# Ordering of the packed FFN weight and scale loads before the Vector engine's weight decode

A Trainium2 kernel in raw Bass, reviewed for correctness before it was run.

## The reference

~~~python
import numpy as np
import jax
import jax.numpy as jnp
def _softmax(x, axis=-1):
    return jax.nn.softmax(x, axis=axis)
def _gelu(x):
    return jax.nn.gelu(x, approximate=True)
def _silu(x):
    return jax.nn.silu(x)
def _sigmoid(x):
    return jax.nn.sigmoid(x)
def _layernorm(x, axis=-1, eps=1e-05):
    m = jnp.mean(x, axis=axis, keepdims=True)
    v = jnp.var(x, axis=axis, keepdims=True)
    return (x - m) / jnp.sqrt(v + eps)
def _scatter_add(tgt, idx, src, axis=0):
    return tgt.at[idx].add(src)
def _segment_sum(src, seg, n):
    return jax.ops.segment_sum(src, seg, n)
kernel_name = 'mk_xattn_ffn_d1_seqx_r8_156796'
def setup_inputs(seed: int=0):
    np.random.seed(seed)
    _w = jnp.asarray
    def _rec_inputs():
        import jax
        import jax.numpy as jnp
        _rk = jax.random.key(seed)
        x = -0.0003929 + 0.9999 * jax.random.normal(jax.random.fold_in(_rk, 1), (8, 128, 256), jnp.float32)
        _lenS = 128 - jax.random.randint(jax.random.fold_in(_rk, 7), (8,), 0, max(1, 128 // 4) + 1, jnp.int32)
        _lenS2 = 128 - jax.random.randint(jax.random.fold_in(_rk, 8), (8,), 0, max(1, 128 // 4) + 1, jnp.int32)
        _ctx_1024P = jax.random.normal(jax.random.fold_in(_rk, 11), (8, 16, 128), jnp.float32)
        _ctx_1024c = jax.random.dirichlet(jax.random.fold_in(_rk, 511), 0.3 * jnp.ones((16,), jnp.float32), (8, 128))
        _ctx_1024t = jnp.einsum('bsk,bkd->bsd', _ctx_1024c, _ctx_1024P)
        _ctx_1024t = _ctx_1024t * jax.lax.rsqrt(jnp.mean(jnp.square(_ctx_1024t)) + 1e-12) * 0.953939
        ctx_1024 = 0.000227908 + 0.99994 * (_ctx_1024t + 0.3 * jax.random.normal(jax.random.fold_in(_rk, 611), (8, 128, 128), jnp.float32))
        return (x, ctx_1024)
    x, ctx_1024 = _rec_inputs()
    def _L0_xattn_setup():
        import jax, jax.numpy as jnp
        import numpy as np
        EPS = 1e-05
        def rmsnorm(x, g, eps=EPS):
            var = jnp.mean(jnp.square(x), axis=-1, keepdims=True)
            return x * jax.lax.rsqrt(var + eps) * g
        key = jax.random.key(seed)
        ks = jax.random.split(key, 8)
        B, Sq, Skv = (2, 512, 64)
        dim, cdim, H, D = (256, 128, 16, 128)
        inner = H * D
        s = lambda f: 1.0 / np.sqrt(f)
        return {'hidden_states': jax.random.normal(ks[0], (B, Sq, dim), jnp.float32), 'encoder_hidden_states': jax.random.normal(ks[1], (B, Skv, cdim), jnp.float32), 'Wq': jax.random.normal(ks[2], (dim, inner), jnp.float32) * s(dim), 'Wk': jax.random.normal(ks[3], (cdim, inner), jnp.float32) * s(cdim), 'Wv': jax.random.normal(ks[4], (cdim, inner), jnp.float32) * s(cdim), 'Wo': jax.random.normal(ks[5], (inner, dim), jnp.float32) * s(inner), 'gq': jnp.ones((D,), jnp.float32), 'gk': jnp.ones((D,), jnp.float32)}
    _L0_xattn_all = _L0_xattn_setup()
    _L0_xattn_in = {k: v for k, v in _L0_xattn_all.items() if k in ('Wq', 'Wk', 'Wv', 'Wo', 'gq', 'gk')}
    del _L0_xattn_all
    def _L0_ffn_setup():
        import jax, jax.numpy as jnp
        import numpy as np
        BLOCK_SIZE = 32
        HIDDEN_SIZE = 256
        MLP_DIM = 2048
        NVFP4_LUT = jnp.array([0.0, 0.5, 1.0, 1.5, 2.0, 3.0, 4.0, 6.0, 0.0, -0.5, -1.0, -1.5, -2.0, -3.0, -4.0, -6.0], dtype=jnp.float32)
        def dequant_nvfp4(W_packed, scales, block=BLOCK_SIZE):
            N = W_packed.shape[0]
            low = W_packed & 15
            high = W_packed >> 4 & 15
            idx = jnp.stack([low, high], axis=-1).reshape(N, -1)
            vals = NVFP4_LUT[idx]
            K = vals.shape[1]
            vals = vals.reshape(N, K // block, block) * scales[:, :, None]
            return vals.reshape(N, K)
        key = jax.random.key(seed)
        ks = jax.random.split(key, 7)
        x = jax.random.normal(ks[0], (4, 32, HIDDEN_SIZE), dtype=jnp.float32)
        gate_W_packed = jax.random.randint(ks[1], (MLP_DIM, HIDDEN_SIZE // 2), 0, 32, dtype=jnp.int32)
        gate_scales = jax.random.uniform(ks[2], (MLP_DIM, HIDDEN_SIZE // BLOCK_SIZE), dtype=jnp.float32) * 0.1 + 0.001
        up_W_packed = jax.random.randint(ks[3], (MLP_DIM, HIDDEN_SIZE // 2), 0, 32, dtype=jnp.int32)
        up_scales = jax.random.uniform(ks[4], (MLP_DIM, HIDDEN_SIZE // BLOCK_SIZE), dtype=jnp.float32) * 0.1 + 0.001
        down_W_packed = jax.random.randint(ks[5], (HIDDEN_SIZE, MLP_DIM // 2), 0, 32, dtype=jnp.int32)
        down_scales = jax.random.uniform(ks[6], (HIDDEN_SIZE, MLP_DIM // BLOCK_SIZE), dtype=jnp.float32) * 0.1 + 0.001
        return {'x': x, 'gate_W_packed': gate_W_packed, 'gate_scales': gate_scales, 'up_W_packed': up_W_packed, 'up_scales': up_scales, 'down_W_packed': down_W_packed, 'down_scales': down_scales}
    _L0_ffn_all = _L0_ffn_setup()
    _L0_ffn_in = {k: v for k, v in _L0_ffn_all.items() if k in ('gate_W_packed', 'gate_scales', 'up_W_packed', 'up_scales', 'down_W_packed', 'down_scales')}
    del _L0_ffn_all
    return {'x': x, 'ctx_1024': ctx_1024, 'L0_xattn_Wq': _L0_xattn_in['Wq'], 'L0_xattn_Wk': _L0_xattn_in['Wk'], 'L0_xattn_Wv': _L0_xattn_in['Wv'], 'L0_xattn_Wo': _L0_xattn_in['Wo'], 'L0_xattn_gq': _L0_xattn_in['gq'], 'L0_xattn_gk': _L0_xattn_in['gk'], 'L0_ffn_gate_W_packed': _L0_ffn_in['gate_W_packed'], 'L0_ffn_gate_scales': _L0_ffn_in['gate_scales'], 'L0_ffn_up_W_packed': _L0_ffn_in['up_W_packed'], 'L0_ffn_up_scales': _L0_ffn_in['up_scales'], 'L0_ffn_down_W_packed': _L0_ffn_in['down_W_packed'], 'L0_ffn_down_scales': _L0_ffn_in['down_scales']}
def reference(x, ctx_1024, L0_xattn_Wq, L0_xattn_Wk, L0_xattn_Wv, L0_xattn_Wo, L0_xattn_gq, L0_xattn_gk, L0_ffn_gate_W_packed, L0_ffn_gate_scales, L0_ffn_up_W_packed, L0_ffn_up_scales, L0_ffn_down_W_packed, L0_ffn_down_scales):
    import jax
    import jax.numpy as jnp
    def _L0_xattn_ref(hidden_states, encoder_hidden_states, Wq, Wk, Wv, Wo, gq, gk):
        import jax, jax.numpy as jnp
        import numpy as np
        EPS = 1e-05
        def rmsnorm(x, g, eps=EPS):
            var = jnp.mean(jnp.square(x), axis=-1, keepdims=True)
            return x * jax.lax.rsqrt(var + eps) * g
        B, Sq, _ = hidden_states.shape
        Skv = encoder_hidden_states.shape[1]
        D = gq.shape[0]
        H = Wq.shape[1] // D
        scale = 1.0 / np.sqrt(D)
        q = (hidden_states @ Wq).reshape(B, Sq, H, D)
        k = (encoder_hidden_states @ Wk).reshape(B, Skv, H, D)
        v = (encoder_hidden_states @ Wv).reshape(B, Skv, H, D)
        q = rmsnorm(q, gq)
        k = rmsnorm(k, gk)
        scores = jnp.einsum('bqhd,bkhd->bhqk', q, k) * scale
        attn = jax.nn.softmax(scores, axis=-1)
        out = jnp.einsum('bhqk,bkhd->bqhd', attn, v)
        out = out.reshape(B, Sq, H * D)
        return out @ Wo
    def _L0_ffn_ref(x, gate_W_packed, gate_scales, up_W_packed, up_scales, down_W_packed, down_scales):
        import jax, jax.numpy as jnp
        import numpy as np
        BLOCK_SIZE = 32
        HIDDEN_SIZE = 256
        MLP_DIM = 2048
        NVFP4_LUT = jnp.array([0.0, 0.5, 1.0, 1.5, 2.0, 3.0, 4.0, 6.0, 0.0, -0.5, -1.0, -1.5, -2.0, -3.0, -4.0, -6.0], dtype=jnp.float32)
        def dequant_nvfp4(W_packed, scales, block=BLOCK_SIZE):
            N = W_packed.shape[0]
            low = W_packed & 15
            high = W_packed >> 4 & 15
            idx = jnp.stack([low, high], axis=-1).reshape(N, -1)
            vals = NVFP4_LUT[idx]
            K = vals.shape[1]
            vals = vals.reshape(N, K // block, block) * scales[:, :, None]
            return vals.reshape(N, K)
        B, S, H = x.shape
        xt = x.reshape(B * S, H)
        Wg = dequant_nvfp4(gate_W_packed, gate_scales)
        Wu = dequant_nvfp4(up_W_packed, up_scales)
        Wd = dequant_nvfp4(down_W_packed, down_scales)
        gate = jnp.einsum('th,nh->tn', xt, Wg)
        up = jnp.einsum('th,nh->tn', xt, Wu)
        gelu = jnp.tanh(0.7978845608028654 * (gate + 0.044715 * gate ** 3)) * gate * 0.5 + gate * 0.5
        inter = gelu * up
        out = jnp.einsum('tn,hn->th', inter, Wd)
        return out.reshape(B, S, H)
    x = x + _L0_xattn_ref(_layernorm(x, axis=-1), ctx_1024, L0_xattn_Wq, L0_xattn_Wk, L0_xattn_Wv, L0_xattn_Wo, L0_xattn_gq, L0_xattn_gk)
    x = x + _L0_ffn_ref(_layernorm(x, axis=-1), L0_ffn_gate_W_packed, L0_ffn_gate_scales, L0_ffn_up_W_packed, L0_ffn_up_scales, L0_ffn_down_W_packed, L0_ffn_down_scales)
    return x
_drawn_inputs = setup_inputs
def setup_inputs(seed=0):
    import zlib
    import numpy as np
    out = dict(_drawn_inputs(seed))
    spreads = {'L0_xattn_gq': (1.0, 0.2), 'L0_xattn_gk': (1.0, 0.2)}
    factors = {}
    for name, (base, spread) in spreads.items():
        noise = np.random.default_rng([zlib.crc32(name.encode()), seed]).standard_normal(out[name].shape)
        drawn = base * np.exp(spread * noise) if base else spread * noise
        out[name] = jnp.asarray(drawn.astype(out[name].dtype))
    for name, factor in factors.items():
        out[name] = (out[name] * factor).astype(out[name].dtype)
    return out
~~~

## The kernel before

This version failed with a data race:

~~~text
RaceCondition: Single-core race (core 0)
READ(stage) without proper synchronization with prior op WRITE(stage) that updates codes_in to 16, but this READ only waited on codes_in >= 0. The prior op is SDMA packets on HWDGE queue of SP (qSPDynamicHW) engines 0,1,2,3,4,5,6,7,8,9,10,11,12,13,14,15 (#10 on engine 0).
Prior Instruction I-63 :  SP DMACopy wait:S[w_lo]>=8 out=[dt.int32@stage_set:[[12288, 128], [1, 6144]]] in=[dt.int32@packed_set:[[6144, 128], [1, 6144]]] queue=qSPDynamicHW mode=Copy oob_is_err=True cce_op=AluOpType.bypass single_packet=False ant_dge_precooked=True  update:S[codes_in]+=16
Current Instruction I-1044 : DVE TensorCopy out=[dt.uint16@k_ring_set+3072:[[4096, 128], [1, 768]]] in=[dt.uint16@stage_set:[[24576, 128], [2, 768]]]  update:S[dve_self]++1
~~~

~~~python
from contextlib import ExitStack
import concourse.bass as bass
from concourse import mybir
from concourse.alu_op_type import AluOpType as ALU
ACT = mybir.ActivationFunctionType
AX_X = mybir.AxisListType.X
F32 = mybir.dt.float32
F16 = mybir.dt.float16
BF16 = mybir.dt.bfloat16
I32 = mybir.dt.int32
U16 = mybir.dt.uint16
P = 128
B, T, DIM = 8, 128, 256
CD = 128
H, D = 16, 128
INNER = H * D
MLP = 2048
BLK = 32
KD = DIM // P
HG = 4
NG = H // HG
NS = B * NG
CH = MLP // (2 * P)
HT = 512
EPS = 1e-5
S_X = 2.0 ** 8
S_W = 2.0 ** 10
S_C = 2.0 ** 7
S_M = 2.0 ** 10
S_Q = 2.0 ** 6
S_K = 2.0 ** 8
S_P = 2.0 ** 10
S_U = 2.0 ** 7
S_F = 2.0 ** 5
S_I = 2.0 ** 3
FP4_BIAS = 2.0 ** 14
def part(view, n, shape):
    names = "abcd"[:len(shape)]
    sizes = dict(zip(names, shape))
    return view[:, 0:n].rearrange(f"p ({' '.join(names)}) -> p {' '.join(names)}", **sizes)
def need(eng, sem, value):
    if not isinstance(value, int) or value > 0:
        eng.wait_ge(sem, value)
def xattn_ffn(nc, x, ctx, ctx_t, wq, wk, wv_t, wo, gq, gk, packed, scales, out):
    with ExitStack() as stack:
        def sb(name, shape, dt):
            return stack.enter_context(nc.sbuf_tensor(name, shape, dt))
        def sem(name):
            return stack.enter_context(nc.semaphore(name))
        bank = [stack.enter_context(nc.psum_tensor(f"bank{i}", [P, 512], F32)) for i in range(8)]
        x_sb = sb("x_sb", [P, B, DIM], F32)
        xt_hi = sb("xt_hi", [P, KD, B * T], F16)
        xt_lo = sb("xt_lo", [P, KD, B * T], F16)
        wq_hi = sb("wq_hi", [P, KD, INNER], F16)
        wq_lo = sb("wq_lo", [P, KD, INNER], F16)
        wk_hi = sb("wk_hi", [P, INNER], F16)
        wk_lo = sb("wk_lo", [P, INNER], F16)
        ct_hi = sb("ct_hi", [P, B * T], F16)
        ct_lo = sb("ct_lo", [P, B * T], F16)
        cx_hi = sb("cx_hi", [P, B * CD], F16)
        cx_lo = sb("cx_lo", [P, B * CD], F16)
        m_hi = sb("m_hi", [P, H, DIM], F16)
        m_lo = sb("m_lo", [P, H, DIM], F16)
        ident = sb("ident", [P, P], F32)
        ones = sb("ones", [P, 1], F32)
        mhalf = sb("mhalf", [P, B], F32)
        gains = sb("gains", [P, 3], F32)
        NF = CH * 3 * DIM
        stage = sb("stage", [P, 2 * NF], F32)
        wq_f = part(stage[:, 0:4096], 4096, (KD, INNER))
        wk_f = stage[:, 4096:6144]
        wv_f = stage[:, 6144:8192]
        wo_f = stage[:, 8192:12288]
        codes = stage[:, 0:NF].bitcast(I32)
        scale_f = stage[:, NF:2 * NF]
        ffn = sb("ffn", [P, 4 * NF], F16)
        wf_hi = ffn[:, 0:2 * NF]
        wf_lo = ffn[:, 2 * NF:4 * NF]
        xn1 = ffn[:, 0:4096].bitcast(F32)
        ct_f = ffn[:, 4096:6144].bitcast(F32)
        cx_f = ffn[:, 6144:8192].bitcast(F32)
        wv_hi, wv_lo = ffn[:, 8192:10240], ffn[:, 10240:12288]
        wo_hi, wo_lo = ffn[:, 12288:16384], ffn[:, 16384:20480]
        q_ring = sb("q_ring", [P, 2, 4, 512], F16)
        k_ring = sb("k_ring", [P, 2, 4, 512], F16)
        u_ring = sb("u_ring", [P, 2, 2, 512], F16)
        pt_ring = sb("pt_ring", [P, 2, 2, 512], F16)
        q_sq = sb("q_sq", [P, 512], F32)
        k_sq = sb("k_sq", [P, HG, T], F32)
        kn = sb("kn", [P, 2, 512], F32)
        prob = sb("prob", [P, 2, 512], F32)
        pn = sb("pn", [P, 2, 512], F32)
        kms = sb("kms", [P, 4, HG], F32)
        kss = sb("kss", [P, 4, HG], F32)
        k_rstd = sb("k_rstd", [P, 4, HG], F32)
        qms = sb("qms", [P, 4, HG], F32)
        q_rstd = sb("q_rstd", [P, 4, HG], F32)
        top = sb("top", [P, 4, HG], F32)
        neg_top = sb("neg_top", [P, 4, HG], F32)
        den = sb("den", [P, 4, HG], F32)
        rden = sb("rden", [P, 4, HG], F32)
        stats = sb("stats", [P, B, 6], F32)
        mean_var = sb("mean_var", [P, B, 2], F32)
        var_eps = sb("var_eps", [P, B], F32)
        rstd = sb("rstd", [P, B], F32)
        def flat(ring):
            return ring[:, :, :, :].rearrange("p a b n -> p (a b n)")
        xn2 = flat(q_ring).bitcast(F32)
        mag = part(flat(k_ring)[:, 0:1536], 1536, (2, 768))
        sgn = part(flat(k_ring)[:, 1536:3072], 1536, (2, 768))
        code16 = flat(k_ring)[:, 3072:3840].bitcast(U16)
        sc_hi = flat(u_ring)[:, 0:768].bitcast(BF16)
        sc_lo = flat(u_ring)[:, 768:1536]
        y = kn[:, :, :].rearrange("p a n -> p (a n)")
        x_in = [sem(f"x_in{i}") for i in range(2)]
        W_NAMES = ("wq0", "wq1", "ct", "wk", "wv", "wo0", "wo1", "cx")
        w_in = {n: sem(f"{n}_in") for n in W_NAMES}
        gains_in, codes_in = sem("gains_in"), sem("codes_in")
        out_done = sem("out_done")
        const_done, gain_done = sem("const_done"), sem("gain_done")
        dve_self = sem("dve_self")
        pool_self = sem("pool_self")
        w_hi, w_lo = sem("w_hi"), sem("w_lo")
        ln_var, ln_rstd, ln_norm = sem("ln_var"), sem("ln_rstd"), sem("ln_norm")
        ln_turned, ln_hi, ln_lo = sem("ln_turned"), sem("ln_hi"), sem("ln_lo")
        m_prod, m_hi_done, m_lo_done = sem("m_prod"), sem("m_hi_done"), sem("m_lo_done")
        k_proj, k_turned, q_proj, q_sumsq = sem("k_proj"), sem("k_turned"), sem("q_proj"), sem("q_sumsq")
        scores, p_turned, mixed, out_proj = sem("scores"), sem("p_turned"), sem("mixed"), sem("out_proj")
        k_squared, kt_hi, q_squared = sem("k_squared"), sem("kt_hi"), sem("q_squared")
        exps, pt_hi = sem("exps"), sem("pt_hi")
        k_summed, k_meansq, k_normed, kt_lo = sem("k_summed"), sem("k_meansq"), sem("k_normed"), sem("kt_lo")
        q_meansq, q_lo, topped, neg_topped = sem("q_meansq"), sem("q_lo"), sem("topped"), sem("neg_topped")
        rden_done, pt_lo, u_hi, u_lo = sem("rden_done"), sem("pt_lo"), sem("u_hi"), sem("u_lo")
        residual = sem("residual")
        k_rstd_done, q_rstd_done, p_normed = sem("k_rstd_done"), sem("q_rstd_done"), sem("p_normed")
        sc_hi_done, decoded = sem("sc_hi_done"), sem("decoded")
        gate_up, gelued, hidden, h_hi, h_lo = (sem(n) for n in ("gate_up", "gelued", "hidden", "h_hi", "h_lo"))
        down, y_done = sem("down"), sem("y_done")
        splits = [
            ("wq0", wq_f[:, 0, :], wq_hi[:, 0, :], wq_lo[:, 0, :], S_W),
            ("wq1", wq_f[:, 1, :], wq_hi[:, 1, :], wq_lo[:, 1, :], S_W),
            ("ct", ct_f, ct_hi[:, :], ct_lo[:, :], S_C),
            ("wk", wk_f, wk_hi[:, :], wk_lo[:, :], S_W),
            ("wv", wv_f, wv_hi, wv_lo, S_W),
            ("wo0", wo_f[:, 0:2048], wo_hi[:, 0:2048], wo_lo[:, 0:2048], S_W),
            ("wo1", wo_f[:, 2048:4096], wo_hi[:, 2048:4096], wo_lo[:, 2048:4096], S_W),
            ("cx", cx_f, cx_hi[:, :], cx_lo[:, :], S_C),
        ]
        MG = H // 2
        def valid(b, off):
            return not isinstance(b, int) or 0 <= NG * b + off < NS
        def steps(eng, step):
            for s in range(-3, NG):
                step(s // NG, s % NG)
            with eng.Fori(1, B - 1) as b:
                for g in range(NG):
                    step(b, g)
            for s in range(NS - NG, NS + 4):
                step(s // NG, s % NG)
        def chunks(eng, chunk):
            chunk(0, 0, True)
            with eng.Fori(1, CH - 1) as c:
                chunk(0, c, True)
            chunk(0, CH - 1, False)
            chunk(1, 0, False)
            with eng.Fori(1, CH) as c:
                chunk(1, c, False)
        block = stack.enter_context(nc.Block())
        @block.sync
        def _(sp):
            x_v = x.rearrange("(b t) n -> t b n", t=T)
            for i in range(2):
                sp.dma_start(x_sb[:, 4 * i:4 * i + 4, :], x_v[:, 4 * i:4 * i + 4, :]).then_inc(x_in[i], 16)
            sp.dma_start(wq_f[:, 0, :], wq[0:P, :]).then_inc(w_in["wq0"], 16)
            sp.dma_start(wq_f[:, 1, :], wq[P:2 * P, :]).then_inc(w_in["wq1"], 16)
            sp.dma_start(ct_f, ctx_t).then_inc(w_in["ct"], 16)
            sp.dma_start(wk_f, wk).then_inc(w_in["wk"], 16)
            sp.dma_start(wv_f, wv_t).then_inc(w_in["wv"], 16)
            wo_v = wo.rearrange("(h d) n -> d h n", d=D)
            for i in range(2):
                sp.dma_start(part(wo_f[:, 2048 * i:2048 * i + 2048], 2048, (8, DIM)),
                             wo_v[:, 8 * i:8 * i + 8, :]).then_inc(w_in[f"wo{i}"], 16)
            sp.dma_start(part(cx_f, 1024, (B, CD)), ctx.rearrange("(b t) c -> t b c", t=T)).then_inc(w_in["cx"], 16)
            sp.wait_ge(w_lo, len(splits))
            sp.dma_start(codes, packed).then_inc(codes_in, 16)
            for i in range(8):
                sp.dma_start(scale_f[16 * i:16 * i + 16, :],
                             scales[i:i + 1, :].broadcast_to([16, NF])).then_inc(codes_in, 16)
            out_v = out.rearrange("(b t) n -> t b n", t=T)
            for half in range(2):
                for i in range(4):
                    sp.wait_ge(y_done, 4 * half + i + 1)
                    sp.dma_start(out_v[:, 4 * half + i, :], y[:, DIM * i:DIM * i + DIM]).then_inc(out_done, 16)
            sp.wait_ge(out_done, 16 * B)
        @block.gpsimd
        def _(pool):
            nc.gpsimd.memset(ident[:, :], 0.0).then_inc(pool_self, 1)
            nc.gpsimd.memset(mhalf[:, :], -0.5).then_inc(pool_self, 1)
            nc.gpsimd.memset(ones[:, :], 1.0).then_inc(pool_self, 1)
            pool.wait_ge(pool_self, 3)
            nc.gpsimd.affine_select(out=ident[:, :], in_=ident[:, :], compare_op=ALU.not_equal, fill=1.0,
                                    base=0, pattern=[[-1, P]], channel_multiplier=1).then_inc(const_done, 1)
            def layer_norm(n):
                pool.wait_ge(ln_var, n)
                nc.gpsimd.tensor_tensor(rstd[:, :], var_eps[:, :], mhalf[:, :], ALU.pow).then_inc(ln_rstd, 1)
            layer_norm(1)
            def step(b, g):
                s = NG * b + g
                if valid(b, g - 1):
                    j, i, q = s - 1, (g - 1) % 2, (g - 1) % 4
                    need(pool, rden_done, j + 1)
                    need(pool, p_turned, j - 1)
                    nc.gpsimd.tensor_tensor(
                        pn[:, i, :].rearrange("p (h k) -> p h k", h=HG),
                        prob[:, i, :].rearrange("p (h k) -> p h k", h=HG),
                        rden[:, q, :].unsqueeze(2).broadcast_to([P, HG, T]), ALU.mult).then_inc(p_normed, 1)
                if valid(b, g + 1):
                    need(pool, q_meansq, s + 2)
                    nc.gpsimd.tensor_tensor(q_rstd[:, (g + 1) % 4, :], qms[:, (g + 1) % 4, :],
                                            mhalf[:, 0:HG], ALU.pow).then_inc(q_rstd_done, 1)
                if valid(b, g + 3):
                    need(pool, k_meansq, s + 4)
                    nc.gpsimd.tensor_tensor(k_rstd[:, (g + 3) % 4, :], kms[:, (g + 3) % 4, :],
                                            mhalf[:, 0:HG], ALU.pow).then_inc(k_rstd_done, 1)
            steps(pool, step)
            layer_norm(2)
        @block.scalar
        def _(act):
            act.dma_start(gains[:, 0:1], gq).then_inc(gains_in, 16)
            act.dma_start(gains[:, 1:2], gk).then_inc(gains_in, 16)
            def split(n):
                name, src, hi, lo, scale = splits[n]
                act.wait_ge(w_in[name], 16)
                nc.scalar.activation(hi, src, ACT.Copy, scale=scale).then_inc(w_hi, 1)
            def layer_norm(n):
                for i in range(4):
                    act.wait_ge(ln_turned, 4 * n + i + 1)
                    nc.scalar.activation(xt_hi[:, :, 256 * i:256 * i + 256],
                                         bank[i][:, :].rearrange("p (k t) -> p k t", k=KD),
                                         ACT.Copy, scale=S_X).then_inc(ln_hi, 1)
            for n in range(4):
                split(n)
            layer_norm(0)
            for n in range(4, len(splits)):
                split(n)
            for i in range(MG):
                act.wait_ge(m_prod, i + 1)
                nc.scalar.activation(m_hi[:, 2 * i:2 * i + 2, :],
                                     bank[4 + i % 4][:, :].rearrange("p (h n) -> p h n", h=2),
                                     ACT.Copy, scale=S_M / S_W ** 2).then_inc(m_hi_done, 1)
            act.wait_ge(gain_done, 1)
            def step(b, g):
                s = NG * b + g
                if valid(b, g - 2):
                    need(act, p_turned, s - 1)
                    nc.scalar.activation(pt_ring[:, 0, (g - 2) % 2, :], bank[2][:, :], ACT.Copy,
                                         scale=S_P).then_inc(pt_hi, 1)
                if valid(b, g):
                    need(act, neg_topped, s + 1)
                    need(act, p_normed, s - 1)
                    for i in range(HG):
                        ins = nc.scalar.activation(prob[:, g % 2, T * i:T * i + T],
                                                   bank[g % 2][:, T * i:T * i + T], ACT.Exp,
                                                   scale=q_rstd[:, g, i:i + 1], bias=neg_top[:, g, i:i + 1],
                                                   accum_out=den[:, g, i:i + 1])
                    ins.then_inc(exps, 1)
                if valid(b, g + 3):
                    need(act, k_proj, s + 4)
                    need(act, k_summed, s + 3)
                    nc.scalar.activation(k_sq[:, :, :].rearrange("p h d -> p (h d)"), bank[4][:, :],
                                         ACT.Square, scale=1.0 / (S_W * S_C)).then_inc(k_squared, 1)
                if valid(b, g + 2):
                    need(act, q_proj, s + 3)
                    nc.scalar.activation(q_ring[:, 0, (g + 2) % 4, :], bank[5][:, :], ACT.Copy,
                                         scale=gains[:, 2:3])
                    nc.scalar.activation(q_sq[:, :], bank[5][:, :], ACT.Square,
                                         scale=1.0 / (S_W * S_X)).then_inc(q_squared, 1)
                    need(act, k_turned, s + 3)
                    nc.scalar.activation(k_ring[:, 0, (g + 2) % 4, :], bank[2][:, :], ACT.Copy,
                                         scale=S_K).then_inc(kt_hi, 1)
            steps(act, step)
            layer_norm(1)
            def scale_hi(c):
                nc.scalar.activation(sc_hi, scale_f[:, bass.ds(c * 768, 768)], ACT.Copy,
                                     scale=S_F * FP4_BIAS).then_inc(sc_hi_done, 1)
            act.wait_ge(codes_in, 16 * 9)
            scale_hi(0)
            def chunk(half, c, decode):
                if decode:
                    need(act, decoded, c + 1)
                    scale_hi(c + 1)
                for i in range(2):
                    u = 2 * (CH * half + c) + i
                    need(act, gate_up, u + 1)
                    need(act, hidden, u - 1)
                    nc.scalar.activation(prob[:, i, :], bank[i][:, :], ACT.Gelu_apprx_tanh,
                                         scale=1.0 / (S_F * S_X)).then_inc(gelued, 1)
                    need(act, hidden, u + 1)
                    need(act, down, u - 1)
                    nc.scalar.activation(pt_ring[:, 0, i, :], pn[:, i, :], ACT.Copy).then_inc(h_hi, 1)
            chunks(act, chunk)
        @block.vector
        def _(dve):
            link_n = [0]
            def link(ins):
                link_n[0] += 1
                ins.then_inc(dve_self, 1)
                dve.wait_ge(dve_self, link_n[0])
            def layer_norm(n, xn):
                for i in range(B):
                    if n == 0 and i % 4 == 0:
                        dve.wait_ge(x_in[i // 4], 16)
                    ins = nc.vector.bn_stats(stats[:, i, :], x_sb[:, i, :])
                link(ins)
                for i in range(B):
                    ins = nc.vector.bn_aggr(mean_var[:, i, :], stats[:, i, :])
                link(ins)
                nc.vector.tensor_scalar(var_eps[:, :], mean_var[:, :, 1], EPS, None, ALU.add).then_inc(ln_var, 1)
                dve.wait_ge(ln_rstd, n + 1)
                for i in range(B):
                    nc.vector.tensor_scalar(xn[:, DIM * i:DIM * i + DIM], x_sb[:, i, :], mean_var[:, i, 0:1],
                                            rstd[:, i:i + 1], ALU.subtract, ALU.mult).then_inc(ln_norm, 1)
            def layer_norm_lo(n):
                for i in range(4):
                    dve.wait_ge(ln_hi, 4 * n + i + 1)
                    nc.vector.scalar_tensor_tensor(
                        out=xt_lo[:, :, 256 * i:256 * i + 256],
                        in0=bank[i][:, :].rearrange("p (k t) -> p k t", k=KD), scalar=S_X,
                        in1=xt_hi[:, :, 256 * i:256 * i + 256],
                        op0=ALU.mult, op1=ALU.subtract).then_inc(ln_lo, 1)
            def split(n):
                name, src, hi, lo, scale = splits[n]
                dve.wait_ge(w_hi, n + 1)
                nc.vector.scalar_tensor_tensor(out=lo, in0=src, scalar=scale, in1=hi, op0=ALU.mult,
                                               op1=ALU.subtract).then_inc(w_lo, 1)
            layer_norm(0, xn1)
            split(0)
            split(1)
            layer_norm_lo(0)
            for n in range(2, len(splits)):
                split(n)
            dve.wait_ge(gains_in, 32)
            nc.vector.scalar_tensor_tensor(out=gains[:, 2:3], in0=gains[:, 0:1], scalar=S_Q / (S_W * S_X),
                                           in1=gains[:, 1:2], op0=ALU.mult, op1=ALU.mult).then_inc(gain_done, 1)
            for i in range(MG):
                dve.wait_ge(m_hi_done, i + 1)
                nc.vector.scalar_tensor_tensor(
                    out=m_lo[:, 2 * i:2 * i + 2, :], in0=bank[4 + i % 4][:, :].rearrange("p (h n) -> p h n", h=2),
                    scalar=S_M / S_W ** 2, in1=m_hi[:, 2 * i:2 * i + 2, :], op0=ALU.mult,
                    op1=ALU.subtract).then_inc(m_lo_done, 1)
            q_c2 = (float(D) ** -0.5 / (S_Q * S_K)) ** 2
            k_c2 = (1.0 / (S_W * S_C)) ** 2
            def step(b, g):
                s = NG * b + g
                if valid(b, g):
                    need(dve, scores, s + 1)
                    nc.vector.reduce_max(top[:, g, :], bank[g % 2][:, :].rearrange("p (h k) -> p h k", h=HG),
                                         AX_X).then_inc(topped, 1)
                if valid(b, g - 1):
                    need(dve, exps, s)
                    nc.vector.reciprocal(rden[:, (g - 1) % 4, :], den[:, (g - 1) % 4, :]).then_inc(rden_done, 1)
                if valid(b, g):
                    need(dve, topped, s + 1)
                    need(dve, q_rstd_done, s + 1)
                    nc.vector.scalar_tensor_tensor(out=neg_top[:, g, :], in0=top[:, g, :], scalar=-1.0,
                                                   in1=q_rstd[:, g, :], op0=ALU.mult,
                                                   op1=ALU.mult).then_inc(neg_topped, 1)
                if valid(b, g - 2):
                    need(dve, pt_hi, s - 1)
                    i = (g - 2) % 2
                    nc.vector.scalar_tensor_tensor(out=pt_ring[:, 1, i, :], in0=bank[2][:, :], scalar=S_P,
                                                   in1=pt_ring[:, 0, i, :], op0=ALU.mult,
                                                   op1=ALU.subtract).then_inc(pt_lo, 1)
                if valid(b, g + 1):
                    need(dve, q_sumsq, s + 2)
                    nc.vector.tensor_scalar(qms[:, (g + 1) % 4, :], bank[7][:, 0:HG], 1.0 / (D * q_c2),
                                            EPS / q_c2, ALU.mult, ALU.add).then_inc(q_meansq, 1)
                if valid(b, g + 2):
                    need(dve, k_rstd_done, s + 3)
                    need(dve, k_turned, s + 1)
                    nc.vector.tensor_tensor(
                        kn[:, g % 2, :].rearrange("p (h d) -> p h d", h=HG),
                        bank[4][:, :].rearrange("p (h d) -> p h d", h=HG),
                        k_rstd[:, (g + 2) % 4, :].unsqueeze(2).broadcast_to([P, HG, D]),
                        ALU.mult).then_inc(k_normed, 1)
                if valid(b, g - 3):
                    i = (g - 3) % 2
                    need(dve, mixed, s - 2)
                    nc.vector.tensor_scalar(u_ring[:, 0, i, :], bank[3][:, :], S_U / (S_C * S_P), None,
                                            ALU.mult).then_inc(u_hi, 1)
                if valid(b, g + 3):
                    need(dve, k_squared, s + 4)
                    nc.vector.reduce_sum(kss[:, (g + 3) % 4, :], k_sq[:, :, :], AX_X).then_inc(k_summed, 1)
                if valid(b, g - 3):
                    need(dve, u_hi, s - 2)
                    nc.vector.scalar_tensor_tensor(out=u_ring[:, 1, i, :], in0=bank[3][:, :],
                                                   scalar=S_U / (S_C * S_P), in1=u_ring[:, 0, i, :],
                                                   op0=ALU.mult, op1=ALU.subtract).then_inc(u_lo, 1)
                if valid(b, g + 3):
                    need(dve, k_summed, s + 4)
                    nc.vector.tensor_scalar(kms[:, (g + 3) % 4, :], kss[:, (g + 3) % 4, :], 1.0 / (D * k_c2),
                                            EPS / k_c2, ALU.mult, ALU.add).then_inc(k_meansq, 1)
                if valid(b, g + 2):
                    i = (g + 2) % 4
                    need(dve, q_squared, s + 3)
                    nc.vector.scalar_tensor_tensor(out=q_ring[:, 1, i, :], in0=bank[5][:, :],
                                                   scalar=gains[:, 2:3], in1=q_ring[:, 0, i, :],
                                                   op0=ALU.mult, op1=ALU.subtract).then_inc(q_lo, 1)
                    need(dve, kt_hi, s + 3)
                    nc.vector.scalar_tensor_tensor(out=k_ring[:, 1, i, :], in0=bank[2][:, :], scalar=S_K,
                                                   in1=k_ring[:, 0, i, :], op0=ALU.mult,
                                                   op1=ALU.subtract).then_inc(kt_lo, 1)
                if g == 3 and valid(b, g - 4):
                    need(dve, out_proj, s - 3)
                    nc.vector.scalar_tensor_tensor(out=x_sb[:, b - 1, :], in0=bank[6][:, 0:DIM],
                                                   scalar=1.0 / (S_M * S_U), in1=x_sb[:, b - 1, :],
                                                   op0=ALU.mult, op1=ALU.add).then_inc(residual, 1)
            steps(dve, step)
            dve.wait_ge(residual, B)
            layer_norm(1, xn2)
            layer_norm_lo(1)
            def decode(c, n):
                def after(k, ins):
                    ins.then_inc(dve_self, 1)
                    dve.wait_ge(dve_self, n + k)
                low = codes[:, bass.ds(c * 768, 768)].bitcast(U16).rearrange("p (n two) -> p n two", two=2)
                after(1, nc.vector.tensor_copy(code16, low[:, :, 0]))
                mag_u, sgn_u = mag.bitcast(U16), sgn.bitcast(U16)
                nc.vector.tensor_scalar(mag_u[:, 0, :], code16, 0x07, 9, ALU.bitwise_and, ALU.logical_shift_left)
                nc.vector.tensor_scalar(sgn_u[:, 0, :], code16, 0x08, 12, ALU.bitwise_and, ALU.logical_shift_left)
                nc.vector.tensor_scalar(mag_u[:, 1, :], code16, 0x70, 5, ALU.bitwise_and, ALU.logical_shift_left)
                after(2, nc.vector.tensor_scalar(sgn_u[:, 1, :], code16, 0x80, 8, ALU.bitwise_and,
                                                 ALU.logical_shift_left))
                nc.vector.tensor_tensor(mag_u, mag_u, sgn_u, ALU.bitwise_or)
                need(dve, sc_hi_done, c + 1)
                after(3, nc.vector.scalar_tensor_tensor(out=sc_lo, in0=scale_f[:, bass.ds(c * 768, 768)],
                                                        scalar=S_F * FP4_BIAS, in1=sc_hi, op0=ALU.mult,
                                                        op1=ALU.subtract))
                for w, sc in ((wf_hi, sc_hi), (wf_lo, sc_lo)):
                    dst = w[:, bass.ds(c * 1536, 1536)].rearrange("p (two n) -> p two n", two=2)
                    ins = nc.vector.tensor_tensor(dst, mag, sc.unsqueeze(1).broadcast_to([P, 2, 768]), ALU.mult)
                ins.then_inc(decoded, 1)
            links = link_n[0]
            decode(0, links)
            def chunk(half, c, with_decode):
                for i in range(2):
                    u = 2 * (CH * half + c) + i
                    need(dve, gelued, u + 1)
                    nc.vector.scalar_tensor_tensor(out=pn[:, i, :], in0=bank[2 + i][:, :],
                                                   scalar=S_I / (S_F * S_X), in1=prob[:, i, :],
                                                   op0=ALU.mult, op1=ALU.mult).then_inc(hidden, 1)
                    if i == 0 and with_decode:
                        decode(c + 1, links + 3 * (c + 1))
                    need(dve, h_hi, u + 1)
                    nc.vector.tensor_tensor(pt_ring[:, 1, i, :], pn[:, i, :], pt_ring[:, 0, i, :],
                                            ALU.subtract).then_inc(h_lo, 1)
            def finish(half):
                for i in range(4):
                    dve.wait_ge(down, 2 * CH * (half + 1))
                    if half:
                        dve.wait_ge(out_done, 16 * (i + 1))
                    nc.vector.scalar_tensor_tensor(out=y[:, DIM * i:DIM * i + DIM], in0=bank[4 + i][:, 0:DIM],
                                                   scalar=1.0 / (S_F * S_I), in1=x_sb[:, 4 * half + i, :],
                                                   op0=ALU.mult, op1=ALU.add).then_inc(y_done, 1)
            chunk(0, 0, True)
            with dve.Fori(1, CH - 1) as c:
                chunk(0, c, True)
            chunk(0, CH - 1, False)
            finish(0)
            with dve.Fori(0, CH) as c:
                chunk(1, c, False)
            finish(1)
        @block.tensor
        def _(pe):
            def three(dst, a, b, first=True, last=True):
                (a_hi, a_lo), (b_hi, b_lo) = a, b
                nc.tensor.matmul(dst, a_hi, b_hi, start=first, stop=False)
                nc.tensor.matmul(dst, a_hi, b_lo, start=False, stop=False)
                return nc.tensor.matmul(dst, a_lo, b_hi, start=False, stop=last)
            def layer_norm(n, xn, step):
                for i in range(4):
                    pe.wait_ge(ln_norm, B * n + 2 * i + 2)
                    for k in range(KD):
                        for t in range(2):
                            row = xn[:, DIM * (2 * i + t):DIM * (2 * i + t) + DIM]
                            src = row[:, P * k:P * k + P] if step == 1 else \
                                row.rearrange("p (f two) -> p two f", two=2)[:, k, :]
                            ins = nc.tensor.transpose(bank[i][:, P * (2 * k + t):P * (2 * k + t) + P], src,
                                                      ident[:, :])
                    ins.then_inc(ln_turned, 1)
            pe.wait_ge(const_done, 1)
            layer_norm(0, xn1, 1)
            pe.wait_ge(w_lo, len(splits))
            for i in range(MG):
                if i >= 4:
                    pe.wait_ge(m_lo_done, i - 3)
                for t in range(2):
                    h = 2 * i + t
                    ins = three(bank[4 + i % 4][:, DIM * t:DIM * t + DIM],
                                (wv_hi[:, CD * h:CD * h + CD], wv_lo[:, CD * h:CD * h + CD]),
                                (wo_hi[:, DIM * h:DIM * h + DIM], wo_lo[:, DIM * h:DIM * h + DIM]))
                ins.then_inc(m_prod, 1)
            pe.wait_ge(m_lo_done, MG)
            pe.wait_ge(ln_lo, 4)
            def step(b, g):
                s = NG * b + g
                if valid(b, g):
                    need(pe, q_lo, s + 1)
                    need(pe, kt_lo, s + 1)
                    need(pe, exps, s - 1)
                    for i in range(HG):
                        c = slice(T * i, T * i + T)
                        ins = three(bank[g % 2][:, c], (q_ring[:, 0, g, c], q_ring[:, 1, g, c]),
                                    (k_ring[:, 0, g, c], k_ring[:, 1, g, c]))
                    ins.then_inc(scores, 1)
                if valid(b, g - 2):
                    need(pe, p_normed, s - 1)
                    if valid(b, g + 1):
                        need(pe, kt_lo, s + 2)
                    else:
                        need(pe, pt_lo, s - 2)
                    for i in range(HG):
                        c = slice(T * i, T * i + T)
                        ins = nc.tensor.transpose(bank[2][:, c], pn[:, (g - 2) % 2, c], ident[:, :])
                    ins.then_inc(p_turned, 1)
                if valid(b, g + 1):
                    need(pe, q_squared, s + 2)
                    need(pe, q_meansq, s + 1)
                    for i in range(HG):
                        ins = nc.tensor.matmul(bank[7][:, i:i + 1], q_sq[:, T * i:T * i + T], ones[:, :],
                                               start=True, stop=True)
                    ins.then_inc(q_sumsq, 1)
                if valid(b, g - 3):
                    need(pe, pt_lo, s - 2)
                    need(pe, u_lo, s - 3)
                    bb = b + (g - 3) // NG
                    c = bass.ds(bb * CD, CD)
                    i = (g - 3) % 2
                    three(bank[3][:, :], (cx_hi[:, c], cx_lo[:, c]),
                          (pt_ring[:, 0, i, :], pt_ring[:, 1, i, :])).then_inc(mixed, 1)
                if valid(b, g + 3):
                    need(pe, k_normed, s + 3)
                    bb, gg = b + (g + 3) // NG, (g + 3) % NG
                    c = bass.ds(bb * T, T)
                    w = slice(512 * gg, 512 * gg + 512)
                    three(bank[4][:, :], (ct_hi[:, c], ct_lo[:, c]),
                          (wk_hi[:, w], wk_lo[:, w])).then_inc(k_proj, 1)
                if valid(b, g + 2):
                    need(pe, q_lo, s + 2)
                    bb, gg = b + (g + 2) // NG, (g + 2) % NG
                    c = bass.ds(bb * T, T)
                    for i in range(HG):
                        w = slice(D * (HG * gg + i), D * (HG * gg + i) + D)
                        for k in range(KD):
                            ins = three(bank[5][:, T * i:T * i + T], (wq_hi[:, k, w], wq_lo[:, k, w]),
                                        (xt_hi[:, k, c], xt_lo[:, k, c]), k == 0, k == KD - 1)
                    ins.then_inc(q_proj, 1)
                    need(pe, k_normed, s + 3)
                    if valid(b, g - 2):
                        need(pe, pt_lo, s - 1)
                    else:
                        need(pe, kt_lo, s + 2)
                    for i in range(HG):
                        c = slice(T * i, T * i + T)
                        ins = nc.tensor.transpose(bank[2][:, c], kn[:, g % 2, c], ident[:, :])
                    ins.then_inc(k_turned, 1)
                if valid(b, g - 4):
                    need(pe, u_lo, s - 3)
                    if g == 0:
                        need(pe, residual, b - 1)
                    for i in range(HG):
                        c = slice(T * i, T * i + T)
                        ins = three(bank[6][:, 0:DIM], (u_ring[:, 0, g % 2, c], u_ring[:, 1, g % 2, c]),
                                    (m_hi[:, HG * g + i, :], m_lo[:, HG * g + i, :]),
                                    g == 0 and i == 0, g == NG - 1 and i == HG - 1)
                    ins.then_inc(out_proj, 1)
            steps(pe, step)
            layer_norm(1, xn2, 2)
            pe.wait_ge(ln_lo, 8)
            def gate_up_proj(half, c, i):
                u = 2 * (CH * half + c) + i
                need(pe, hidden, u - 1)
                for mat in range(2):
                    for k in range(KD):
                        w = bass.ds(c * 1536 + (768 * k + 256 * mat + P * i), P)
                        t = slice(HT * half, HT * half + HT)
                        ins = three(bank[2 * mat + i][:, :], (wf_hi[:, w], wf_lo[:, w]),
                                    (xt_hi[:, k, t], xt_lo[:, k, t]), k == 0, k == KD - 1)
                ins.then_inc(gate_up, 1)
            def down_proj(half, c, i, first=False, last=False):
                u = 2 * (CH * half + c) + i
                need(pe, h_lo, u + 1)
                w = bass.ds(c * 1536 + (768 * i + 512), DIM)
                for t in range(4):
                    a = slice(P * t, P * t + P)
                    ins = three(bank[4 + t][:, 0:DIM], (pt_ring[:, 0, i, a], pt_ring[:, 1, i, a]),
                                (wf_hi[:, w], wf_lo[:, w]), first, last)
                ins.then_inc(down, 1)
            for half in range(2):
                if half:
                    pe.wait_ge(y_done, 4)
                need(pe, decoded, 1)
                gate_up_proj(half, 0, 0)
                gate_up_proj(half, 0, 1)
                down_proj(half, 0, 0, first=True)
                with pe.Fori(1, CH) as c:
                    if half == 0:
                        need(pe, decoded, c + 1)
                    gate_up_proj(half, c, 0)
                    down_proj(half, c - 1, 1)
                    gate_up_proj(half, c, 1)
                    down_proj(half, c, 0)
                down_proj(half, CH - 1, 1, last=True)
def kernel(**inputs):
    import numpy as np
    import concourse.bacc as bacc
    from concourse.bass_utils import run_bass_kernel_spmd
    a = {n: np.asarray(v) for n, v in inputs.items()}
    def columns(w):
        return w.T.reshape(w.shape[1], CH, P, 2).transpose(0, 1, 3, 2).reshape(w.shape[1], CH, 2 * P)
    dp, ds = a["L0_ffn_down_W_packed"], a["L0_ffn_down_scales"]
    down_codes = dp.T.reshape(CH, P, DIM).transpose(1, 0, 2)
    down_scales = ds.T.reshape(CH, 2 * P // BLK, DIM).transpose(1, 0, 2)
    codes = np.stack([columns(a["L0_ffn_gate_W_packed"]), columns(a["L0_ffn_up_W_packed"]), down_codes], axis=2)
    scales = np.stack([columns(a["L0_ffn_gate_scales"]), columns(a["L0_ffn_up_scales"]), down_scales], axis=2)
    arrays = {
        "x": a["x"].reshape(B * T, DIM),
        "ctx": a["ctx_1024"].reshape(B * T, CD),
        "ctx_t": a["ctx_1024"].reshape(B * T, CD).T,
        "wq": a["L0_xattn_Wq"],
        "wk": a["L0_xattn_Wk"],
        "wv_t": a["L0_xattn_Wv"].reshape(CD, H, D).transpose(2, 1, 0).reshape(D, H * CD),
        "wo": a["L0_xattn_Wo"],
        "gq": a["L0_xattn_gq"].reshape(D, 1),
        "gk": a["L0_xattn_gk"].reshape(D, 1),
        "packed": codes.reshape(P, CH * 3 * DIM),
        "scales": scales.reshape(8, CH * 3 * DIM),
    }
    arrays = {n: np.ascontiguousarray(v) for n, v in arrays.items()}
    nc = bacc.Bacc("TRN2", target_bir_lowering=False, num_devices=1)
    args = [nc.dram_tensor(n, v.shape, mybir.dt.from_np(v.dtype), kind="ExternalInput").ap()
            for n, v in arrays.items()]
    out = nc.dram_tensor("out", (B * T, DIM), F32, kind="ExternalOutput").ap()
    xattn_ffn(nc, *args, out)
    r = run_bass_kernel_spmd(nc, [arrays], core_ids=[0])
    return r.results[0]["out"].reshape(B, T, DIM)
~~~

## The change

The change makes the Vector engine wait for all nine loads of packed FP4 codes and block scales before it starts decoding FFN weights. The loads reuse the staging buffer that earlier held the attention weights, and all of them count on `codes_in`. Waiting once for the full count of 144 covers the first decode and every later chunk, because the whole packed matrix and all scales arrive together.

~~~diff
--- before.py
+++ after.py
@@ -439,8 +439,9 @@
                 for w, sc in ((wf_hi, sc_hi), (wf_lo, sc_lo)):
                     dst = w[:, bass.ds(c * 1536, 1536)].rearrange("p (two n) -> p two n", two=2)
                     ins = nc.vector.tensor_tensor(dst, mag, sc.unsqueeze(1).broadcast_to([P, 2, 768]), ALU.mult)
                 ins.then_inc(decoded, 1)
+            dve.wait_ge(codes_in, 16 * 9)
             links = link_n[0]
             decode(0, links)
             def chunk(half, c, with_decode):
                 for i in range(2):
~~~

## The check

The check is the build for the chip, then a run in the instruction-level simulator with its race detector on. The run must end, and the outputs must be finite and agree with the reference within bounds. The ways it can end:

A. it passes
B. a data race: two accesses to the same memory (SBUF, PSUM or DRAM) that nothing orders, a PSUM bank conflict among them
C. a semaphore race: a wait that different increments can meet, or an increment or clear that is not ordered with a wait and can change what the wait sees
D. deadlock or hang: instructions wait on each other for ever, whether the build finds the cycle, the simulator stops, or the run times out
E. NaN or inf turns up in an output or on the way
F. wrong values: finite, but they differ from the reference by more than the check allows
G. a read of memory that was never written or still holds another tile's data, or an access out of bounds
H. the build refuses the kernel: no space, an operand or instruction that the hardware rules do not allow, or a check of the builder such as low-precision accumulation
I. the chip stops the program with an error

## The review, before the run

**The reported race.** `codes` and `scale_f` overlay `stage`. SP writes them after `sp.wait_ge(w_lo, len(splits))`, so every split has finished reading the old contents. One code load and eight scale loads each add 16 to `codes_in`, a total of 144. The new `dve.wait_ge(codes_in, 16 * 9)` waits for the whole total, so no subset of the loads can meet it. It stands before `decode(0, links)`, and later decodes inherit it. SP's load depends only on `w_lo`, so no cycle arises.

**Decode chain.** `links` is 4, two per layer norm. Each decode adds 3 to `dve_self`, and `decode(c + 1, links + 3 * (c + 1))` matches that over c = 0..6. `sc_hi_done` reaches 8. ACT overwrites `sc_hi` only after `decoded >= c + 1`. `mag`, `sgn`, `code16` and `sc_lo` are rewritten only after a later `dve_self` wait. Safe.

**Overlays.**
- `k_ring`, `q_ring` and `u_ring` are last read by PE. DVE passes `out_proj >= 32` and ACT passes `ln_turned >= 8` before reuse.
- `wf_hi` and `wf_lo` cover `xn1`, `wv_*` and `wo_*`. Those reads are closed by `ln_hi` and `m_hi_done`.

**FFN loop.**
- Gate/up banks: `need(pe, hidden, u - 1)` covers ACT's and DVE's reads of trip u-2.
- `prob`: the same `hidden` count guards its reuse.
- `pt_ring`: ACT waits `down >= u - 1`, and DVE inherits that through `h_hi`.
- `pn`: `h_hi` from trip u-1 guards it.
- Banks 4–7: `down` is 16 after half 0 and 32 after half 1, matching `2 * CH * (half + 1)`. PE waits `y_done >= 4` before half 1.
- Trips 0 to 3 were walked in order on PE, ACT and DVE with no cycle found.

**Layout and numerics.** Partition p holds features 2p and 2p+1, which agrees with the step-2 transpose and with p // 16 as the scale block. Shifting FP4 bits left by 9 gives value × 2^-14 in fp16. A product with a bf16 scale needs about 10 significant bits, and the largest weight is about 19. `pn` stays far below the fp16 limit. The earlier version built with the same tensors and operands, so space and operand rules look settled.

**Least trusted: `out_done` and the reuse of `y`.** In half 0, SP issues four output DMAs from `y[:, DIM * i:DIM * i + DIM]`, each after one more `y_done`. Nothing waits for one DMA before the next is issued, so all four can be in flight, and all add to `out_done`.

In half 1, `finish` does `dve.wait_ge(out_done, 16 * (i + 1))` and then overwrites slice i. These are partial waits on a shared count. The Trainium skill's "DMA: Bandwidth & Descriptors" page says the 16 engines finish independently, and that a wait for 16·(k+1) can be filled by a later DMA's early completions. It asks for one semaphore per DMA in flight.

With numbers: at `out_done >= 16`, eight engines may have finished DMAs 0 and 1 while the other eight have finished neither. The sum is 16 and slice 0 is still being read. By i = 3, half 1's first three DMAs may also be counting toward 64.

In simulated time half 0's stores are long finished. That did not excuse the `stage` read, whose load also had the rest of attention to land. The checker judges order, not elapsed time. Inputs consumed one by one have their own semaphores (`x_in`, `w_in`), while `codes_in` and `gains_in` are waited on only at their totals. `out_done` alone is waited on at partial counts.

The remaining doubt is whether the checker takes equal-width DMAs on one SP queue as completing in order. If it does, DMA 0 simply takes the count to 16 and this wait passes.

Chances: A 0.39, B 0.08, C 0.42, D 0.02, E 0.01, F 0.04, G 0.01, H 0.02, I 0.01.

Forecast: C

## The result

The version failed with a semaphore race.

~~~text
SemaphoreRace: DVE (I-1192) waits for semaphore $112 out_done >= 16, which can be met by SP (I-73) (incremented it to 16) and also by SP (I-79) (incremented it to 64): on hardware the wait may pass after either.
~~~

## The repair

A later version passed the same check. Against the failing version:

~~~diff
--- before.py
+++ after.py
@@ -459,7 +459,7 @@
                 for i in range(4):
                     dve.wait_ge(down, 2 * CH * (half + 1))
                     if half:
-                        dve.wait_ge(out_done, 16 * (i + 1))
+                        dve.wait_ge(out_done, 16 * 4)
                     nc.vector.scalar_tensor_tensor(out=y[:, DIM * i:DIM * i + DIM], in0=bank[4 + i][:, 0:DIM],
                                                    scalar=1.0 / (S_F * S_I), in1=x_sb[:, 4 * half + i, :],
                                                    op0=ALU.mult, op1=ALU.add).then_inc(y_done, 1)
~~~

## Why

**The fault.** In `finish`, half 1 reuses the four slices of `y` that half 0's output stores read. The guard is `dve.wait_ge(out_done, 16 * (i + 1))`. It treats `out_done` as if 16 meant that store 0 had finished, 32 that stores 0 and 1 had, and so on.

SP issues the stores with `sp.wait_ge(y_done, 4 * half + i + 1)` followed by a `dma_start` that ends in `.then_inc(out_done, 16)`. That wait is on DVE's result, not on the previous store. In half 0 DVE does not wait on `out_done` at all, because of `if half:`. All four stores can therefore be in flight together, and all four add to one count.

**How the message arises.** The only wait on `out_done` with the value 16 in DVE's code is half 1, i = 0, so that is I-1192. Each store adds 16 and SP issues them in loop order. The increment to 16 is thus half 0's first store, and the increment to 64 its fourth.

No wait orders the completion of one against the other. The checker therefore lets the fourth store's increment meet the wait meant for the first. No whole store need overtake another for this: the sum can be reached in parts, because each engine adds its own share, for example when four engines have finished all four stores and twelve have finished none. DVE would then overwrite slice 0 while the first store is still reading it.

**The change under test.** The added `dve.wait_ge(codes_in, 16 * 9)` is sound. Nine loads of 16 make 144, so only the complete set meets it. The earlier race on `stage` is not reported again, and the repaired version keeps this line and passes. The line has nothing to do with the new message. The `out_done` wait is the same in the version before, whose run was reported for the decode read, which stands earlier in DVE's code.

**The repair.** `16 * (i + 1)` becomes `16 * 4`. It is the only changed line, and the version with it passed the check.

At half 1, i = 0, at most four stores can have been issued. SP's fifth store needs `y_done` at 5, and the fifth `y_done` comes from the very `scalar_tensor_tensor` that stands behind this wait. So 64 can be reached only when all four stores of half 0 have delivered their full 16. After that every slice of `y` is free.

For i = 1 to 3 the wait is already met. Half 1's own stores may be raising the count past 64 by then, but this does no harm, since each reads a slice that DVE does not write again. The repair also closes the old waits for 32, 48 and 64, where half 1's increments could have stood in for missing ones from half 0.

This is a cure, not a silencing: the first wait of half 1 now asks for the total of everything that can have been issued by then. Its price is that slice 0 also waits for stores 1 to 3. One semaphore per slice would keep the finer waits (not run).

**Not settled.** The message names the stores that reach 16 and 64 and not those that reach 32 and 48; why it chose that pair is not shown. No run shows wrong output from this fault.

## On a chip

The fault is a real hazard on a chip: the Trainium skill's "DMA: Bandwidth & Descriptors" page says that DMAs in flight on one semaphore can fill each other's counts, and reports stale data on trn2 from it. Here DVE could overwrite a slice of `y` that a store is still reading, which would put wrong rows into the output. The whole second half of the FFN stands between those stores and the reuse, so damage looks unlikely in practice, but no line forbids it and no chip run is shown.

## The review in hindsight

The review forecast C and named the right wait. The deciding step was to ask of each DMA semaphore whether it is waited on at its total or at a part: "`out_done` alone is waited on at partial counts". It backed this with a worked sum, eight engines done with two stores and eight with none, which makes 16 while slice 0 is still being read.

It also refused the comfort that the stores would be long finished in simulated time. Its open doubt was whether the checker takes DMAs on one SP queue as completing in order. The message settles that for these stores, since it lets the fourth meet the wait meant for the first.

The result bears out its closure of the changed line: the full count of 144 on `codes_in` removed the reported race and stayed in the passing version.

## What to carry to other kernels

When several DMAs add to one semaphore and can be in flight together, a wait for less than the total of all that can have been issued does not by itself show which DMA has finished. Check that the wait asks for that total, or that each DMA in flight has its own semaphore. When using a total, check that no further DMA on the same semaphore can be issued before the first such wait has passed. After a race is mended, check the waits further on in the code as well, because the first report need not be the only fault.
